# A change to a kernel

A Trainium2 kernel in raw Bass. Each change is traced through the code before it is run; then its result is given, and at the end why.

## The reference

~~~python
import numpy as np
import jax
import jax.numpy as jnp
def _softmax(x, axis=-1):
    return jax.nn.softmax(x, axis=axis)
def _gelu(x):
    return jax.nn.gelu(x, approximate=True)
def _silu(x):
    return jax.nn.silu(x)
def _sigmoid(x):
    return jax.nn.sigmoid(x)
def _layernorm(x, axis=-1, eps=1e-05):
    m = jnp.mean(x, axis=axis, keepdims=True)
    v = jnp.var(x, axis=axis, keepdims=True)
    return (x - m) / jnp.sqrt(v + eps)
def _scatter_add(tgt, idx, src, axis=0):
    return tgt.at[idx].add(src)
def _segment_sum(src, seg, n):
    return jax.ops.segment_sum(src, seg, n)
kernel_name = 'mk_rec_standalone_d1_rec_r8_cd14e1'
def setup_inputs(seed: int=0):
    np.random.seed(seed)
    _w = jnp.asarray
    def _rec_inputs():
        import jax
        import jax.numpy as jnp
        _rk = jax.random.key(seed)
        r_F = -7.10856e-05 + 0.999911 * jax.random.normal(jax.random.fold_in(_rk, 1), (2048, 64, 128), jnp.float32)
        return r_F
    r_F = _rec_inputs()
    def _L0_rec_setup():
        import jax, jax.numpy as jnp
        import numpy as np
        B, NF, D = (1024, 64, 128)
        key = jax.random.key(seed)
        k1, k2, k3, k4 = jax.random.split(key, 4)
        F = jax.random.normal(k1, (B, NF, D), dtype=jnp.float32)
        W = jax.random.normal(k2, (NF, NF, D), dtype=jnp.float32) * 0.05
        K_w = jax.random.normal(k3, (D, D), dtype=jnp.float32) * (1.0 / np.sqrt(D))
        Q_w = jax.random.normal(k4, (D, D), dtype=jnp.float32) * (1.0 / np.sqrt(D))
        return {'F': F, 'W': W, 'K_w': K_w, 'Q_w': Q_w}
    _L0_rec_all = _L0_rec_setup()
    _L0_rec_in = {k: v for k, v in _L0_rec_all.items() if k in ('W', 'K_w', 'Q_w')}
    del _L0_rec_all
    return {'r_F': r_F, 'L0_rec_W': _L0_rec_in['W'], 'L0_rec_K_w': _L0_rec_in['K_w'], 'L0_rec_Q_w': _L0_rec_in['Q_w']}
def reference(r_F, L0_rec_W, L0_rec_K_w, L0_rec_Q_w):
    import jax
    import jax.numpy as jnp
    def _L0_rec_ref(F, W, K_w, Q_w):
        import jax, jax.numpy as jnp
        import numpy as np
        B, NF, D = (1024, 64, 128)
        Kf = jnp.einsum('bjd,ed->bje', F, K_w)
        S = jnp.einsum('bid,bjd->bij', F, Kf)
        out = jnp.einsum('bij,ijd->bid', S, W)
        out = out + jnp.einsum('bid,ed->bie', F, Q_w)
        return out
    y = _L0_rec_ref(r_F, L0_rec_W, L0_rec_K_w, L0_rec_Q_w)
    return y
_drawn_inputs = setup_inputs
def setup_inputs(seed=0):
    import zlib
    import numpy as np
    out = dict(_drawn_inputs(seed))
    spreads = {}
    factors = {}
    for name, (base, spread) in spreads.items():
        noise = np.random.default_rng([zlib.crc32(name.encode()), seed]).standard_normal(out[name].shape)
        drawn = base * np.exp(spread * noise) if base else spread * noise
        out[name] = jnp.asarray(drawn.astype(out[name].dtype))
    for name, factor in factors.items():
        out[name] = (out[name] * factor).astype(out[name].dtype)
    return out
~~~

## The kernel

This version passes the check below.

~~~python
from contextlib import ExitStack
import concourse.bass as bass
from concourse import mybir
F32 = mybir.dt.float32
F32R = mybir.dt.float32r
ALU = mybir.AluOpType
COPY = mybir.ActivationFunctionType.Copy
P = 128
D = 128
N = 64
B = 2048
TILES = B // P
UNITS = 8
UB = P // UNITS
TOK = UB * N
KP = UB // 2
HALF = N // 2
IR = HALF // UNITS
BANK = 512
CK = BANK // (2 * N)
CHUNKS = UNITS * TOK // BANK
FIRST = 4
PIECES = FIRST * TOK // BANK
PAIRS = UNITS // 2
RING = 6
SPLIT = 3
OBUF = 5
WARM = 8
FILL = {2: 50}
FILL.update((t, 108) for t in range(3, TILES))
BOTH = [v for v in range(FIRST, TILES * UNITS) if v in (4, 5) or v >= UNITS and v % UNITS in (0, 4, 6)]
def build(nc, f_0, f_t, k_t, q_t, w, out):
    with ExitStack() as ctx:
        def sbuf(name, shape, dt=F32):
            return ctx.enter_context(nc.sbuf_tensor(name, shape, dt))
        def psum(name, shape):
            return ctx.enter_context(nc.psum_tensor(name, shape, F32))
        def sem(name):
            return ctx.enter_context(nc.semaphore(name))
        f_ring = sbuf("f_ring", [D, RING, 2, KP, 2, N])
        f_hi = sbuf("f_hi", [D, SPLIT, TOK], F32R)
        f_lo = sbuf("f_lo", [D, SPLIT, TOK], F32R)
        kf = sbuf("kf", [D, UNITS, KP, 2, N])
        s_t = sbuf("s_t", [P, HALF, P])
        w_sb = sbuf("w_sb", [P, HALF, D])
        q_out = sbuf("q_out", [D, 2, N, P])
        o_sb = sbuf("o_sb", [D, OBUF, 2, IR * P])
        k_raw, q_raw = s_t[:, 0, :], s_t[:, 1, :]
        k_hi = sbuf("k_hi", [D, D], F32R)
        k_lo = sbuf("k_lo", [D, D], F32R)
        q_hi = sbuf("q_hi", [D, D], F32R)
        q_lo = sbuf("q_lo", [D, D], F32R)
        zeros = f_hi[:, 2, 0:BANK]
        ps = psum("ps", [P, 8, BANK])
        f_half = [sem(f"f_half{n}") for n in range(4)]
        f_first = [sem(f"f_first{n}") for n in range(PIECES)]
        f_in = [sem(f"f_in{n}") for n in range(RING)]
        k_in, q_in, w_in = sem("k_in"), sem("q_in"), sem("w_in")
        o_stored = [sem(f"o_stored{n}") for n in range(OBUF)]
        zeros_done = sem("zeros_done")
        khi_done, klo_done = sem("khi_done"), sem("klo_done")
        qhi_done, qlo_done = sem("qhi_done"), sem("qlo_done")
        fhi_first, fhi_dve, flo_first = sem("fhi_first"), sem("fhi_dve"), sem("flo_first")
        fhi_done, flo_done = sem("fhi_done"), sem("flo_done")
        k_done, kf_copied = sem("k_done"), sem("kf_copied")
        q_done, q_copied = sem("q_done"), sem("q_copied")
        s_done, s_copied, s_copied_act = sem("s_done"), sem("s_copied"), sem("s_copied_act")
        o_done, out_done, out_half = sem("o_done"), sem("out_done"), sem("out_half")
        def wait(eng, semaphore, count):
            if count > 0:
                eng.wait_ge(semaphore, count)
        def f_cols(c):
            return f_ring[:, c // 4, c // 2 % 2, c % 2 * CK:(c % 2 + 1) * CK, :, :].rearrange("d k h i -> d (k h i)")
        def f_half_cols(h):
            return f_ring[:, 0, 0, h * (CK // 2):(h + 1) * (CK // 2), :, :].rearrange("d k h i -> d (k h i)")
        def half_cols(h):
            return slice(h * (BANK // 2), (h + 1) * (BANK // 2))
        def piece_cols(c):
            return slice(c % 2 * BANK, (c % 2 + 1) * BANK)
        def f_unit(v):
            return f_ring[:, v // 2 % RING, v % 2, :, :, :].rearrange("d k h i -> d (k h i)")
        def f_loads(v):
            return v // 2 // RING + (1 if v // 2 % RING >= 2 else 0)
        def scores_of(p):
            return ps[:, 2 * p:2 * p + 2, :].rearrange("p e (k s m) -> p s m (e k)", k=KP, s=2)
        def same_cols(p):
            return slice(2 * p * KP, 2 * (p + 1) * KP)
        def cross_cols(p):
            return slice(N + 2 * p * KP, N + 2 * (p + 1) * KP)
        def scores_of_unit(e):
            return ps[:, e, :].rearrange("p (k s m) -> p s m k", k=KP, s=2)
        def same_unit(e):
            return slice(e * KP, (e + 1) * KP)
        def cross_unit(e):
            return slice(N + e * KP, N + (e + 1) * KP)
        lower, upper = slice(0, N), slice(N, P)
        block = ctx.enter_context(nc.Block())
        @block.sync
        def _(sp):
            def load_half(h):
                sp.dma_start(f_half_cols(h), f_0[h // 2, :, half_cols(h % 2)]).then_inc(f_half[h], 16)
            def load_first(c):
                sp.dma_start(f_cols(c), f_0[c, :, :]).then_inc(f_first[c], 16)
            def load_f(p):
                sp.dma_start(f_ring[:, p % RING, :, :, :, :].rearrange("d u k h i -> d (u k h i)"),
                             f_t[p, :, :]).then_inc(f_in[p % RING], 16)
            def load_next(t, j):
                p = t * PAIRS + j + RING
                if p < TILES * PAIRS:
                    if j == 0:
                        sp.wait_ge(s_done, t * UNITS + 7)
                    else:
                        sp.wait_ge(s_done, t * UNITS + 2 * j + 2)
                        sp.wait_ge(k_done, (t + 1) * CHUNKS + 4 * j - 2)
                    load_f(p)
            def store(t, k):
                n = t * UNITS + k
                sp.wait_ge(out_done, n + 1)
                sp.dma_start(out[t, k, :, :],
                             o_sb[:, n % OBUF, :, :].rearrange("d s n -> d (s n)")).then_inc(o_stored[n % OBUF], 16)
            load_half(0)
            load_half(2)
            load_half(3)
            for c in range(2, PIECES):
                load_first(c)
            for p in range(2, RING):
                load_f(p)
            sp.dma_start(w_sb[:, :, :].rearrange("j m d -> j (m d)"), w).then_inc(w_in, 16)
            for t in range(TILES):
                if t >= 1:
                    for k in range(4, UNITS):
                        store(t - 1, k)
                for j in range(PAIRS):
                    load_next(t, j)
                if t < TILES - 1:
                    for k in range(4):
                        store(t, k)
            t = TILES - 1
            slot = t * UNITS % OBUF
            sp.wait_ge(out_half, 1)
            sp.dma_start(out[t, 0, :, 0:IR * P], o_sb[:, slot, 0, :]).then_inc(o_stored[slot], 16)
            sp.wait_ge(out_done, t * UNITS + 1)
            sp.dma_start(out[t, 0, :, IR * P:2 * IR * P], o_sb[:, slot, 1, :]).then_inc(o_stored[slot], 16)
            for k in range(1, UNITS):
                store(t, k)
            for n in range(OBUF):
                uses = len(range(n, TILES * UNITS, OBUF)) + (1 if n == slot else 0)
                sp.wait_ge(o_stored[n], 16 * uses)
        @block.scalar
        def _(act):
            def split_half(h):
                act.wait_ge(f_half[h], 16)
                nc.scalar.activation(f_hi[:, 0, half_cols(h)], f_half_cols(h), COPY).then_inc(fhi_first, 1)
            def split_first(c):
                act.wait_ge(f_first[c], 16)
                wait(act, q_done, 2 * (c // 2 - SPLIT) + 2)
                nc.scalar.activation(f_hi[:, c // 2 % SPLIT, piece_cols(c)], f_cols(c), COPY).then_inc(fhi_first, 1)
            def split_f(v):
                if v >= TILES * UNITS:
                    return
                act.wait_ge(f_in[v // 2 % RING], 16 * f_loads(v))
                act.wait_ge(q_done, 2 * (v - SPLIT) + 2)
                nc.scalar.activation(f_hi[:, v % SPLIT, :], f_unit(v), COPY).then_inc(fhi_done, 1)
            def copy_kf(t, c):
                act.wait_ge(k_done, t * CHUNKS + c + 1)
                nc.scalar.activation(kf[:, c // 2, c % 2 * CK:(c % 2 + 1) * CK, :, :].rearrange("d k h i -> d (k h i)"),
                                     ps[:, 2 * c % 8, :], COPY).then_inc(kf_copied, 1)
            def copy_q(t, c):
                act.wait_ge(q_done, t * CHUNKS + c + 1)
                if c == 0:
                    wait(act, out_done, (t - 1) * UNITS)
                at = c * CK
                nc.scalar.activation(
                    q_out[:, t % 2, :, :].rearrange("d i (h b) -> d i h b", h=2)[:, :, :, at:at + CK],
                    ps[:, (2 * c + 1) % 8, :].rearrange("d (k h i) -> d i h k", k=CK, h=2),
                    COPY).then_inc(q_copied, 1)
            def copy_s(t, p):
                act.wait_ge(s_done, t * UNITS + 2 * p + 2)
                src, same, cross = scores_of(p), same_cols(p), cross_cols(p)
                nc.scalar.activation(s_t[:, :, same], src[:, 0, :, :], COPY)
                nc.scalar.activation(s_t[upper, :, cross], src[lower, 1, :, :], COPY)
                nc.scalar.activation(s_t[lower, :, cross], src[upper, 1, :, :], COPY).then_inc(s_copied_act, 1)
            act.dma_start(k_raw, k_t).then_inc(k_in, 16)
            act.dma_start(f_half_cols(1), f_0[0, :, half_cols(1)]).then_inc(f_half[1], 16)
            act.dma_start(q_raw, q_t).then_inc(q_in, 16)
            act.wait_ge(k_in, 16)
            nc.scalar.activation(k_hi[:, :], k_raw, COPY).then_inc(khi_done, 1)
            split_half(0)
            split_half(1)
            act.wait_ge(q_in, 16)
            nc.scalar.activation(q_hi[:, :], q_raw, COPY).then_inc(qhi_done, 1)
            split_half(2)
            split_half(3)
            copy_kf(0, 0)
            copy_q(0, 0)
            split_first(3)
            copy_kf(0, 1)
            copy_q(0, 1)
            copy_kf(0, 2)
            split_first(5)
            copy_q(0, 2)
            copy_kf(0, 3)
            copy_q(0, 3)
            split_first(7)
            for c in range(4, CHUNKS):
                copy_kf(0, c)
                copy_q(0, c)
                if c == 7:
                    split_f(6)
                if c == 9:
                    split_f(7)
                if c == 13:
                    split_f(9)
            split_f(10)
            for t in range(1, TILES):
                copy_s(t - 1, 1)
                copy_s(t - 1, 3)
                for c in range(CHUNKS):
                    copy_kf(t, c)
                    copy_q(t, c)
                    if c % 4 == 1:
                        split_f(t * UNITS + 3 + c // 2)
                split_f((t + 1) * UNITS + 2)
            t, e = TILES - 1, UNITS - 1
            copy_s(t, 1)
            copy_s(t, 2)
            act.wait_ge(s_done, t * UNITS + e + 1)
            src, same, cross = scores_of_unit(e), same_unit(e), cross_unit(e)
            nc.scalar.activation(s_t[:, :, same], src[:, 0, :, :], COPY)
            nc.scalar.activation(s_t[upper, :, cross], src[lower, 1, :, :], COPY)
            nc.scalar.activation(s_t[lower, :, cross], src[upper, 1, :, :], COPY).then_inc(s_copied_act, 1)
        @block.vector
        def _(dve):
            def low_half(h):
                dve.wait_ge(fhi_first, h + 1)
                nc.vector.tensor_tensor(f_lo[:, 0, half_cols(h)], f_half_cols(h), f_hi[:, 0, half_cols(h)].bitcast(F32),
                                        ALU.subtract).then_inc(flo_first, 1)
            def low_piece(c):
                slot, cols = c // 2 % SPLIT, piece_cols(c)
                nc.vector.tensor_tensor(f_lo[:, slot, cols], f_cols(c), f_hi[:, slot, cols].bitcast(F32),
                                        ALU.subtract).then_inc(flo_first, 1)
            def low_first(c):
                dve.wait_ge(fhi_first, (c + 7) // 2)
                low_piece(c)
            def both_first(c):
                dve.wait_ge(f_first[c], 16)
                wait(dve, q_done, 2 * (c // 2 - SPLIT) + 2)
                if c == 4:
                    dve.wait_ge(k_done, 1)
                nc.vector.tensor_copy(f_hi[:, c // 2 % SPLIT, piece_cols(c)], f_cols(c)).then_inc(fhi_dve, 1)
                dve.wait_ge(fhi_dve, c // 2)
                low_piece(c)
            def low_unit(v):
                nc.vector.tensor_tensor(f_lo[:, v % SPLIT, :], f_unit(v), f_hi[:, v % SPLIT, :].bitcast(F32),
                                        ALU.subtract).then_inc(flo_done, 1)
            def low_f(v):
                if v >= TILES * UNITS:
                    return
                dve.wait_ge(fhi_done, sum(1 for x in range(FIRST, v + 1) if x not in BOTH))
                low_unit(v)
            def both_f(v):
                if v >= TILES * UNITS:
                    return
                dve.wait_ge(f_in[v // 2 % RING], 16 * f_loads(v))
                dve.wait_ge(q_done, 2 * (v - SPLIT) + 2)
                nc.vector.tensor_copy(f_hi[:, v % SPLIT, :], f_unit(v)).then_inc(fhi_dve, 1)
                dve.wait_ge(fhi_dve, 3 + sum(1 for x in BOTH if x <= v))
                low_unit(v)
            def copy_s(t, p):
                dve.wait_ge(s_done, t * UNITS + 2 * p + 2)
                src, same, cross = scores_of(p), same_cols(p), cross_cols(p)
                nc.vector.tensor_copy(s_t[:, :, same], src[:, 0, :, :])
                nc.vector.tensor_copy(s_t[upper, :, cross], src[lower, 1, :, :])
                nc.vector.tensor_copy(s_t[lower, :, cross], src[upper, 1, :, :]).then_inc(s_copied, 1)
            def sum_out(t, k):
                n = t * UNITS + k
                dve.wait_ge(o_done, n + 1)
                if k == 0:
                    dve.wait_ge(q_copied, (t + 1) * CHUNKS)
                again = 1 if n - OBUF == (TILES - 1) * UNITS else 0
                wait(dve, o_stored[n % OBUF], (n // OBUF + again) * 16)
                bank = 2 * k % 8
                nc.vector.tensor_tensor(
                    o_sb[:, n % OBUF, :, :], ps[:, bank:bank + 2, :],
                    q_out[:, t % 2, :, :].rearrange("d (s m) b -> d s (m b)", s=2)[:, :, k * IR * P:(k + 1) * IR * P],
                    ALU.add).then_inc(out_done, 1)
            def half_sum(k, half):
                t, bank = TILES - 1, 2 * k % 8
                n = t * UNITS + k
                return nc.vector.tensor_tensor(
                    o_sb[:, n % OBUF, half, :], ps[:, bank + half, :],
                    q_out[:, t % 2, half * HALF + k * IR:half * HALF + (k + 1) * IR, :].rearrange("d m b -> d (m b)"),
                    ALU.add)
            nc.vector.memset(zeros.bitcast(F32), 0.0).then_inc(zeros_done, 1)
            dve.wait_ge(khi_done, 1)
            nc.vector.tensor_tensor(k_lo[:, :], k_raw, k_hi[:, :].bitcast(F32),
                                    ALU.subtract).then_inc(klo_done, 1)
            low_half(0)
            low_half(1)
            dve.wait_ge(qhi_done, 1)
            nc.vector.tensor_tensor(q_lo[:, :], q_raw, q_hi[:, :].bitcast(F32),
                                    ALU.subtract).then_inc(qlo_done, 1)
            low_half(2)
            low_half(3)
            for c in range(2, PIECES, 2):
                both_first(c)
                low_first(c + 1)
            both_f(4)
            both_f(5)
            low_f(6)
            low_f(7)
            both_f(8)
            low_f(9)
            for t in range(TILES - 1):
                v = (t + 1) * UNITS
                copy_s(t, 0)
                low_f(v + 2)
                copy_s(t, 2)
                low_f(v + 3)
                both_f(v + 4)
                low_f(v + 5)
                both_f(v + 6)
                low_f(v + 7)
                both_f(v + 8)
                low_f(v + 9)
                for k in range(UNITS):
                    sum_out(t, k)
            t = TILES - 1
            copy_s(t, 0)
            e = UNITS - 2
            dve.wait_ge(s_done, t * UNITS + e + 1)
            src, same, cross = scores_of_unit(e), same_unit(e), cross_unit(e)
            nc.vector.tensor_copy(s_t[:, :, same], src[:, 0, :, :])
            nc.vector.tensor_copy(s_t[upper, :, cross], src[lower, 1, :, :])
            nc.vector.tensor_copy(s_t[lower, :, cross], src[upper, 1, :, :]).then_inc(s_copied, 1)
            n = t * UNITS
            dve.wait_ge(o_done, n + 1)
            dve.wait_ge(q_copied, TILES * CHUNKS)
            dve.wait_ge(o_stored[n % OBUF], n // OBUF * 16)
            half_sum(0, 0).then_inc(out_half, 1)
            half_sum(0, 1).then_inc(out_done, 1)
            for k in range(1, UNITS):
                sum_out(t, k)
        @block.tensor
        def _(pe):
            def three(dst, w_hi, w_lo, hi, lo):
                nc.tensor.matmul(dst, w_hi[:, :], hi, start=True, stop=False)
                nc.tensor.matmul(dst, w_hi[:, :], lo, start=False, stop=False)
                return nc.tensor.matmul(dst, w_lo[:, :], hi, start=False, stop=True)
            def k_product(c):
                three(ps[:, 2 * c % 8, :], k_hi, k_lo, f_hi[:, c // 2 % SPLIT, piece_cols(c)],
                      f_lo[:, c // 2 % SPLIT, piece_cols(c)]).then_inc(k_done, 1)
            def q_product(c):
                three(ps[:, (2 * c + 1) % 8, :], q_hi, q_lo, f_hi[:, c // 2 % SPLIT, piece_cols(c)],
                      f_lo[:, c // 2 % SPLIT, piece_cols(c)]).then_inc(q_done, 1)
            def k_halves(c):
                for h in range(2):
                    pe.wait_ge(flo_first, 2 * c + h + 1)
                    ins = three(ps[:, 2 * c, half_cols(h)], k_hi, k_lo, f_hi[:, 0, half_cols(2 * c + h)],
                                f_lo[:, 0, half_cols(2 * c + h)])
                ins.then_inc(k_done, 1)
            def project(t):
                for c in range(CHUNKS):
                    n = t * CHUNKS + c
                    if n < 2:
                        k_halves(n)
                        if n == 0:
                            pe.wait_ge(qlo_done, 1)
                        q_product(n)
                        continue
                    if n < PIECES:
                        pe.wait_ge(flo_first, n + 3)
                    elif n % 2 == 0:
                        pe.wait_ge(flo_done, n // 2 - FIRST + 1)
                    if c >= 4:
                        pe.wait_ge(kf_copied, n - 3)
                    elif t >= 1:
                        pe.wait_ge(s_copied_act if c % 2 else s_copied, (t - 1) * 2 + c // 2 + 1)
                    k_product(n)
                    if c >= 4:
                        pe.wait_ge(q_copied, n - 3)
                    q_product(n)
                    for x in range(FILL.get(t, 0) * c // CHUNKS, FILL.get(t, 0) * (c + 1) // CHUNKS):
                        pe.wait_ge(zeros_done, 1)
            def scores(t, e):
                v = t * UNITS + e
                for k in range(KP):
                    for h in range(2):
                        rows = f_ring[:, v // 2 % RING, v % 2, k, h, :].rearrange("d (s m) -> d s m", s=2)
                        if h:
                            rows = rows[:, ::-1, :]
                        ins = nc.tensor.matmul(ps[h * N:(h + 1) * N, e, k * N:(k + 1) * N],
                                               kf[:, e, k, h, :], rows, start=True, stop=True)
                ins.then_inc(s_done, 1)
            def scores_tile(t):
                for e in range(UNITS):
                    if t == 0:
                        pe.wait_ge(kf_copied, max(2 * e + 2, 13 + e // 2))
                        if e % 2:
                            pe.wait_ge(q_copied, 13 + e // 2)
                    elif e % 2 == 0:
                        pe.wait_ge(out_done, (t - 1) * UNITS + 5 + e // 2)
                    scores(t, e)
            def row_block(t, k):
                bank = 2 * k % 8
                for x in range(IR):
                    m = k * IR + x
                    for s in range(2):
                        half = slice(s * N, (s + 1) * N)
                        cols = s_t[half, m, :].rearrange("p (h b) -> p h b", h=2)
                        if s:
                            cols = cols[:, ::-1, :]
                        ins = nc.tensor.matmul(ps[:, bank + s, x * P:(x + 1) * P], w_sb[half, m, :], cols,
                                               start=True, stop=True)
                ins.then_inc(o_done, 1)
            def rows_tile(t):
                if t == 0:
                    pe.wait_ge(w_in, 16)
                if t == TILES - 1:
                    pe.wait_ge(s_copied, 2 * t + 2)
                    pe.wait_ge(s_copied_act, 2 * t + 3)
                for k in range(UNITS):
                    if k >= 4:
                        pe.wait_ge(out_done, t * UNITS + k - 3)
                    elif t < TILES - 1:
                        pe.wait_ge(kf_copied, (t + 1) * CHUNKS + 13 + k)
                        pe.wait_ge(q_copied, (t + 1) * CHUNKS + 13 + k)
                    row_block(t, k)
            pe.wait_ge(zeros_done, 1)
            for n in range(WARM):
                nc.tensor.matmul(ps[:, 0, :], zeros[:, 0:P], zeros, start=True, stop=True)
            pe.wait_ge(klo_done, 1)
            project(0)
            for t in range(TILES):
                scores_tile(t)
                if t < TILES - 1:
                    project(t + 1)
                rows_tile(t)
def kernel(r_F, L0_rec_W, L0_rec_K_w, L0_rec_Q_w):
    import numpy as np
    import concourse.bacc as bacc
    from concourse.bass_utils import run_bass_kernel_spmd
    f = np.asarray(r_F).reshape(B // (2 * UB), 2 * TOK, D)
    arrays = {
        "f_0": np.ascontiguousarray(f[:2].reshape(PIECES, BANK, D).transpose(0, 2, 1)),
        "f_t": np.ascontiguousarray(f.transpose(0, 2, 1)),
        "k_t": np.ascontiguousarray(np.asarray(L0_rec_K_w).T),
        "q_t": np.ascontiguousarray(np.asarray(L0_rec_Q_w).T),
        "w": np.ascontiguousarray(np.asarray(L0_rec_W).reshape(2, HALF, N, D).transpose(0, 2, 1, 3)).reshape(P, HALF * D),
    }
    nc = bacc.Bacc("TRN2", target_bir_lowering=False, num_devices=1, dynamic_dma_scratch_size=1024)
    args = [nc.dram_tensor(n, a.shape, F32, kind="ExternalInput").ap() for n, a in arrays.items()]
    out = nc.dram_tensor("out", (TILES, UNITS, D, 2 * IR * P), F32, kind="ExternalOutput").ap()
    build(nc, *args, out)
    r = run_bass_kernel_spmd(nc, [arrays], core_ids=[0])
    o = np.asarray(r.results[0]["out"]).reshape(TILES, UNITS, D, 2, IR, 2, N)
    return np.ascontiguousarray(o.transpose(0, 6, 5, 3, 1, 4, 2)).reshape(B, N, D)
~~~

## The check

Each version is built for the chip and then run in the instruction-level simulator with its race detector on. The run must end, and the outputs must be finite and agree with the reference within bounds. A version can fail by a data race, a semaphore race, a deadlock, NaN or inf, wrong values, a read of memory that it has not written, or a refusal by the build. The simulator fills memory that was never written with NaN and refuses most reads of bytes that still belong to an earlier tile.

## Change 1, to the kernel above

~~~diff
--- before.py
+++ after.py
@@ -25,11 +25,13 @@
 RING = 6
 SPLIT = 3
 OBUF = 5
-WARM = 8
-FILL = {2: 50}
+WARM = 6
+HALVES = (TILES - 2, UNITS - 1)
+HALVED = HALVES[0] * UNITS + HALVES[1]
+FILL = {1: 0, 2: 50}
 FILL.update((t, 108) for t in range(3, TILES))
 BOTH = [v for v in range(FIRST, TILES * UNITS) if v in (4, 5) or v >= UNITS and v % UNITS in (0, 4, 6)]
-def build(nc, f_0, f_t, k_t, q_t, w, out):
+def build(nc, f_t, k_t, q_t, w, out):
     with ExitStack() as ctx:
         def sbuf(name, shape, dt=F32):
             return ctx.enter_context(nc.sbuf_tensor(name, shape, dt))
@@ -51,9 +53,10 @@
         q_hi = sbuf("q_hi", [D, D], F32R)
         q_lo = sbuf("q_lo", [D, D], F32R)
         zeros = f_hi[:, 2, 0:BANK]
+        s_last = f_ring[:, RING - 2:RING, :, :, :, :].rearrange("d r u k h i -> d (r u k h i)").rearrange(
+            "p (m b) -> p m b", b=P)
         ps = psum("ps", [P, 8, BANK])
-        f_half = [sem(f"f_half{n}") for n in range(4)]
-        f_first = [sem(f"f_first{n}") for n in range(PIECES)]
+        f_piece, f_second = [sem("f_piece0"), sem("f_piece1")], sem("f_second")
         f_in = [sem(f"f_in{n}") for n in range(RING)]
         k_in, q_in, w_in = sem("k_in"), sem("q_in"), sem("w_in")
         o_stored = [sem(f"o_stored{n}") for n in range(OBUF)]
@@ -65,7 +68,8 @@
         k_done, kf_copied = sem("k_done"), sem("kf_copied")
         q_done, q_copied = sem("q_done"), sem("q_copied")
         s_done, s_copied, s_copied_act = sem("s_done"), sem("s_copied"), sem("s_copied_act")
-        o_done, out_done, out_half = sem("o_done"), sem("out_done"), sem("out_half")
+        o_done, out_done = sem("o_done"), sem("out_done")
+        o_half, out_half = sem("o_half"), sem("out_half")
         def wait(eng, semaphore, count):
             if count > 0:
                 eng.wait_ge(semaphore, count)
@@ -80,15 +84,27 @@
         def f_unit(v):
             return f_ring[:, v // 2 % RING, v % 2, :, :, :].rearrange("d k h i -> d (k h i)")
         def f_loads(v):
-            return v // 2 // RING + (1 if v // 2 % RING >= 2 else 0)
-        def scores_of(p):
-            return ps[:, 2 * p:2 * p + 2, :].rearrange("p e (k s m) -> p s m (e k)", k=KP, s=2)
+            return v // 2 // RING + (1 if v // 2 % RING else 0)
+        def wait_first(eng, c):
+            if c < 2:
+                eng.wait_ge(f_piece[c], 16)
+            elif c < 4:
+                eng.wait_ge(f_second, 16)
+            else:
+                eng.wait_ge(f_in[1], 16)
+        def score_bank(t, e):
+            return (e + (6 if t == TILES - 1 else 0)) % 8
+        def scores_of(t, p):
+            bank = score_bank(t, 2 * p)
+            return ps[:, bank:bank + 2, :].rearrange("p e (k s m) -> p s m (e k)", k=KP, s=2)
+        def scores_in(t):
+            return s_last if t == TILES - 1 else s_t
         def same_cols(p):
             return slice(2 * p * KP, 2 * (p + 1) * KP)
         def cross_cols(p):
             return slice(N + 2 * p * KP, N + 2 * (p + 1) * KP)
         def scores_of_unit(e):
-            return ps[:, e, :].rearrange("p (k s m) -> p s m k", k=KP, s=2)
+            return ps[:, score_bank(TILES - 1, e), :].rearrange("p (k s m) -> p s m k", k=KP, s=2)
         def same_unit(e):
             return slice(e * KP, (e + 1) * KP)
         def cross_unit(e):
@@ -97,10 +113,8 @@
         block = ctx.enter_context(nc.Block())
         @block.sync
         def _(sp):
-            def load_half(h):
-                sp.dma_start(f_half_cols(h), f_0[h // 2, :, half_cols(h % 2)]).then_inc(f_half[h], 16)
-            def load_first(c):
-                sp.dma_start(f_cols(c), f_0[c, :, :]).then_inc(f_first[c], 16)
+            def load_piece(c):
+                sp.dma_start(f_cols(c), f_t[0, :, c * BANK:(c + 1) * BANK]).then_inc(f_piece[c], 16)
             def load_f(p):
                 sp.dma_start(f_ring[:, p % RING, :, :, :, :].rearrange("d u k h i -> d (u k h i)"),
                              f_t[p, :, :]).then_inc(f_in[p % RING], 16)
@@ -115,15 +129,19 @@
                     load_f(p)
             def store(t, k):
                 n = t * UNITS + k
+                if (t, k) == HALVES:
+                    for x, done in enumerate((out_half, out_done)):
+                        sp.wait_ge(done, 1 if x == 0 else n + 1)
+                        sp.dma_start(out[t, k, :, x * BANK:(x + 1) * BANK],
+                                     o_sb[:, n % OBUF, x, :]).then_inc(o_stored[n % OBUF], 16)
+                    return
                 sp.wait_ge(out_done, n + 1)
                 sp.dma_start(out[t, k, :, :],
                              o_sb[:, n % OBUF, :, :].rearrange("d s n -> d (s n)")).then_inc(o_stored[n % OBUF], 16)
-            load_half(0)
-            load_half(2)
-            load_half(3)
-            for c in range(2, PIECES):
-                load_first(c)
-            for p in range(2, RING):
+            load_piece(0)
+            load_piece(1)
+            sp.dma_start(f_unit(1), f_t[0, :, TOK:2 * TOK]).then_inc(f_second, 16)
+            for p in range(1, RING):
                 load_f(p)
             sp.dma_start(w_sb[:, :, :].rearrange("j m d -> j (m d)"), w).then_inc(w_in, 16)
             for t in range(TILES):
@@ -132,27 +150,20 @@
                         store(t - 1, k)
                 for j in range(PAIRS):
                     load_next(t, j)
-                if t < TILES - 1:
-                    for k in range(4):
-                        store(t, k)
-            t = TILES - 1
-            slot = t * UNITS % OBUF
-            sp.wait_ge(out_half, 1)
-            sp.dma_start(out[t, 0, :, 0:IR * P], o_sb[:, slot, 0, :]).then_inc(o_stored[slot], 16)
-            sp.wait_ge(out_done, t * UNITS + 1)
-            sp.dma_start(out[t, 0, :, IR * P:2 * IR * P], o_sb[:, slot, 1, :]).then_inc(o_stored[slot], 16)
-            for k in range(1, UNITS):
-                store(t, k)
+                for k in range(4):
+                    store(t, k)
+            for k in range(4, UNITS):
+                store(TILES - 1, k)
             for n in range(OBUF):
-                uses = len(range(n, TILES * UNITS, OBUF)) + (1 if n == slot else 0)
+                uses = len(range(n, TILES * UNITS, OBUF)) + (1 if n == HALVED % OBUF else 0)
                 sp.wait_ge(o_stored[n], 16 * uses)
         @block.scalar
         def _(act):
             def split_half(h):
-                act.wait_ge(f_half[h], 16)
+                wait_first(act, h // 2)
                 nc.scalar.activation(f_hi[:, 0, half_cols(h)], f_half_cols(h), COPY).then_inc(fhi_first, 1)
             def split_first(c):
-                act.wait_ge(f_first[c], 16)
+                wait_first(act, c)
                 wait(act, q_done, 2 * (c // 2 - SPLIT) + 2)
                 nc.scalar.activation(f_hi[:, c // 2 % SPLIT, piece_cols(c)], f_cols(c), COPY).then_inc(fhi_first, 1)
             def split_f(v):
@@ -176,12 +187,11 @@
                     COPY).then_inc(q_copied, 1)
             def copy_s(t, p):
                 act.wait_ge(s_done, t * UNITS + 2 * p + 2)
-                src, same, cross = scores_of(p), same_cols(p), cross_cols(p)
-                nc.scalar.activation(s_t[:, :, same], src[:, 0, :, :], COPY)
-                nc.scalar.activation(s_t[upper, :, cross], src[lower, 1, :, :], COPY)
-                nc.scalar.activation(s_t[lower, :, cross], src[upper, 1, :, :], COPY).then_inc(s_copied_act, 1)
+                src, dst, same, cross = scores_of(t, p), scores_in(t), same_cols(p), cross_cols(p)
+                nc.scalar.activation(dst[:, :, same], src[:, 0, :, :], COPY)
+                nc.scalar.activation(dst[upper, :, cross], src[lower, 1, :, :], COPY)
+                nc.scalar.activation(dst[lower, :, cross], src[upper, 1, :, :], COPY).then_inc(s_copied_act, 1)
             act.dma_start(k_raw, k_t).then_inc(k_in, 16)
-            act.dma_start(f_half_cols(1), f_0[0, :, half_cols(1)]).then_inc(f_half[1], 16)
             act.dma_start(q_raw, q_t).then_inc(q_in, 16)
             act.wait_ge(k_in, 16)
             nc.scalar.activation(k_hi[:, :], k_raw, COPY).then_inc(khi_done, 1)
@@ -226,9 +236,9 @@
             copy_s(t, 2)
             act.wait_ge(s_done, t * UNITS + e + 1)
             src, same, cross = scores_of_unit(e), same_unit(e), cross_unit(e)
-            nc.scalar.activation(s_t[:, :, same], src[:, 0, :, :], COPY)
-            nc.scalar.activation(s_t[upper, :, cross], src[lower, 1, :, :], COPY)
-            nc.scalar.activation(s_t[lower, :, cross], src[upper, 1, :, :], COPY).then_inc(s_copied_act, 1)
+            nc.scalar.activation(s_last[:, :, same], src[:, 0, :, :], COPY)
+            nc.scalar.activation(s_last[upper, :, cross], src[lower, 1, :, :], COPY)
+            nc.scalar.activation(s_last[lower, :, cross], src[upper, 1, :, :], COPY).then_inc(s_copied_act, 1)
         @block.vector
         def _(dve):
             def low_half(h):
@@ -243,7 +253,7 @@
                 dve.wait_ge(fhi_first, (c + 7) // 2)
                 low_piece(c)
             def both_first(c):
-                dve.wait_ge(f_first[c], 16)
+                wait_first(dve, c)
                 wait(dve, q_done, 2 * (c // 2 - SPLIT) + 2)
                 if c == 4:
                     dve.wait_ge(k_done, 1)
@@ -268,29 +278,33 @@
                 low_unit(v)
             def copy_s(t, p):
                 dve.wait_ge(s_done, t * UNITS + 2 * p + 2)
-                src, same, cross = scores_of(p), same_cols(p), cross_cols(p)
-                nc.vector.tensor_copy(s_t[:, :, same], src[:, 0, :, :])
-                nc.vector.tensor_copy(s_t[upper, :, cross], src[lower, 1, :, :])
-                nc.vector.tensor_copy(s_t[lower, :, cross], src[upper, 1, :, :]).then_inc(s_copied, 1)
+                src, dst, same, cross = scores_of(t, p), scores_in(t), same_cols(p), cross_cols(p)
+                nc.vector.tensor_copy(dst[:, :, same], src[:, 0, :, :])
+                nc.vector.tensor_copy(dst[upper, :, cross], src[lower, 1, :, :])
+                nc.vector.tensor_copy(dst[lower, :, cross], src[upper, 1, :, :]).then_inc(s_copied, 1)
             def sum_out(t, k):
                 n = t * UNITS + k
                 dve.wait_ge(o_done, n + 1)
                 if k == 0:
                     dve.wait_ge(q_copied, (t + 1) * CHUNKS)
-                again = 1 if n - OBUF == (TILES - 1) * UNITS else 0
+                again = 1 if n - OBUF == HALVED else 0
                 wait(dve, o_stored[n % OBUF], (n // OBUF + again) * 16)
                 bank = 2 * k % 8
                 nc.vector.tensor_tensor(
                     o_sb[:, n % OBUF, :, :], ps[:, bank:bank + 2, :],
                     q_out[:, t % 2, :, :].rearrange("d (s m) b -> d s (m b)", s=2)[:, :, k * IR * P:(k + 1) * IR * P],
                     ALU.add).then_inc(out_done, 1)
-            def half_sum(k, half):
-                t, bank = TILES - 1, 2 * k % 8
-                n = t * UNITS + k
-                return nc.vector.tensor_tensor(
-                    o_sb[:, n % OBUF, half, :], ps[:, bank + half, :],
-                    q_out[:, t % 2, half * HALF + k * IR:half * HALF + (k + 1) * IR, :].rearrange("d m b -> d (m b)"),
-                    ALU.add)
+            def sum_halves(t, k):
+                n, bank = t * UNITS + k, 2 * k % 8
+                dve.wait_ge(o_stored[n % OBUF], n // OBUF * 16)
+                for x in range(2):
+                    dve.wait_ge(o_half if x == 0 else o_done, 1 if x == 0 else n + 1)
+                    nc.vector.tensor_tensor(
+                        o_sb[:, n % OBUF, x, :].rearrange("d (s b) -> d s b", s=2),
+                        ps[:, bank:bank + 2, x * 2 * P:(x + 1) * 2 * P],
+                        q_out[:, t % 2, :, :].rearrange("d (s m) b -> d s (m b)", s=2)[
+                            :, :, (k * IR + 2 * x) * P:(k * IR + 2 * x + 2) * P],
+                        ALU.add).then_inc(out_half if x == 0 else out_done, 1)
             nc.vector.memset(zeros.bitcast(F32), 0.0).then_inc(zeros_done, 1)
             dve.wait_ge(khi_done, 1)
             nc.vector.tensor_tensor(k_lo[:, :], k_raw, k_hi[:, :].bitcast(F32),
@@ -324,22 +338,18 @@
                 both_f(v + 8)
                 low_f(v + 9)
                 for k in range(UNITS):
-                    sum_out(t, k)
+                    if (t, k) != HALVES:
+                        sum_out(t, k)
             t = TILES - 1
             copy_s(t, 0)
             e = UNITS - 2
             dve.wait_ge(s_done, t * UNITS + e + 1)
             src, same, cross = scores_of_unit(e), same_unit(e), cross_unit(e)
-            nc.vector.tensor_copy(s_t[:, :, same], src[:, 0, :, :])
-            nc.vector.tensor_copy(s_t[upper, :, cross], src[lower, 1, :, :])
-            nc.vector.tensor_copy(s_t[lower, :, cross], src[upper, 1, :, :]).then_inc(s_copied, 1)
-            n = t * UNITS
-            dve.wait_ge(o_done, n + 1)
-            dve.wait_ge(q_copied, TILES * CHUNKS)
-            dve.wait_ge(o_stored[n % OBUF], n // OBUF * 16)
-            half_sum(0, 0).then_inc(out_half, 1)
-            half_sum(0, 1).then_inc(out_done, 1)
-            for k in range(1, UNITS):
+            nc.vector.tensor_copy(s_last[:, :, same], src[:, 0, :, :])
+            nc.vector.tensor_copy(s_last[upper, :, cross], src[lower, 1, :, :])
+            nc.vector.tensor_copy(s_last[lower, :, cross], src[upper, 1, :, :]).then_inc(s_copied, 1)
+            sum_halves(*HALVES)
+            for k in range(UNITS):
                 sum_out(t, k)
         @block.tensor
         def _(pe):
@@ -354,10 +364,14 @@
                 three(ps[:, (2 * c + 1) % 8, :], q_hi, q_lo, f_hi[:, c // 2 % SPLIT, piece_cols(c)],
                       f_lo[:, c // 2 % SPLIT, piece_cols(c)]).then_inc(q_done, 1)
             def k_halves(c):
-                for h in range(2):
-                    pe.wait_ge(flo_first, 2 * c + h + 1)
-                    ins = three(ps[:, 2 * c, half_cols(h)], k_hi, k_lo, f_hi[:, 0, half_cols(2 * c + h)],
-                                f_lo[:, 0, half_cols(2 * c + h)])
+                for h in range(2 * c, 2 * c + 2):
+                    dst, cols = ps[:, 2 * c, half_cols(h % 2)], half_cols(h)
+                    pe.wait_ge(fhi_first, h + 1)
+                    nc.tensor.matmul(dst, k_hi[:, :], f_hi[:, 0, cols], start=True, stop=False)
+                    pe.wait_ge(klo_done, 1)
+                    nc.tensor.matmul(dst, k_lo[:, :], f_hi[:, 0, cols], start=False, stop=False)
+                    pe.wait_ge(flo_first, h + 1)
+                    ins = nc.tensor.matmul(dst, k_hi[:, :], f_lo[:, 0, cols], start=False, stop=True)
                 ins.then_inc(k_done, 1)
             def project(t):
                 for c in range(CHUNKS):
@@ -389,7 +403,7 @@
                         rows = f_ring[:, v // 2 % RING, v % 2, k, h, :].rearrange("d (s m) -> d s m", s=2)
                         if h:
                             rows = rows[:, ::-1, :]
-                        ins = nc.tensor.matmul(ps[h * N:(h + 1) * N, e, k * N:(k + 1) * N],
+                        ins = nc.tensor.matmul(ps[h * N:(h + 1) * N, score_bank(t, e), k * N:(k + 1) * N],
                                                kf[:, e, k, h, :], rows, start=True, stop=True)
                 ins.then_inc(s_done, 1)
             def scores_tile(t):
@@ -399,7 +413,7 @@
                         if e % 2:
                             pe.wait_ge(q_copied, 13 + e // 2)
                     elif e % 2 == 0:
-                        pe.wait_ge(out_done, (t - 1) * UNITS + 5 + e // 2)
+                        pe.wait_ge(out_done, (t - 1) * UNITS + (4 if t == TILES - 1 else 5) + e // 2)
                     scores(t, e)
             def row_block(t, k):
                 bank = 2 * k % 8
@@ -407,42 +421,50 @@
                     m = k * IR + x
                     for s in range(2):
                         half = slice(s * N, (s + 1) * N)
-                        cols = s_t[half, m, :].rearrange("p (h b) -> p h b", h=2)
+                        cols = scores_in(t)[half, m, :].rearrange("p (h b) -> p h b", h=2)
                         if s:
                             cols = cols[:, ::-1, :]
                         ins = nc.tensor.matmul(ps[:, bank + s, x * P:(x + 1) * P], w_sb[half, m, :], cols,
                                                start=True, stop=True)
+                    if (t, k) == HALVES and x == 1:
+                        ins.then_inc(o_half, 1)
                 ins.then_inc(o_done, 1)
             def rows_tile(t):
                 if t == 0:
                     pe.wait_ge(w_in, 16)
-                if t == TILES - 1:
-                    pe.wait_ge(s_copied, 2 * t + 2)
-                    pe.wait_ge(s_copied_act, 2 * t + 3)
-                for k in range(UNITS):
-                    if k >= 4:
-                        pe.wait_ge(out_done, t * UNITS + k - 3)
-                    elif t < TILES - 1:
+                for k in range(UNITS if t < TILES - 2 else UNITS - 1):
+                    if k < 4:
                         pe.wait_ge(kf_copied, (t + 1) * CHUNKS + 13 + k)
                         pe.wait_ge(q_copied, (t + 1) * CHUNKS + 13 + k)
+                    else:
+                        pe.wait_ge(out_done, t * UNITS + k - 3)
+                    row_block(t, k)
+            def rows_end():
+                t = TILES - 1
+                pe.wait_ge(s_copied, 2 * t + 1)
+                row_block(*HALVES)
+                pe.wait_ge(s_copied, 2 * t + 2)
+                pe.wait_ge(s_copied_act, 2 * t + 3)
+                for k in range(UNITS):
+                    if k >= 3:
+                        pe.wait_ge(out_done, t * UNITS + k - 3)
                     row_block(t, k)
             pe.wait_ge(zeros_done, 1)
             for n in range(WARM):
                 nc.tensor.matmul(ps[:, 0, :], zeros[:, 0:P], zeros, start=True, stop=True)
-            pe.wait_ge(klo_done, 1)
             project(0)
             for t in range(TILES):
                 scores_tile(t)
                 if t < TILES - 1:
                     project(t + 1)
-                rows_tile(t)
+                    rows_tile(t)
+            rows_end()
 def kernel(r_F, L0_rec_W, L0_rec_K_w, L0_rec_Q_w):
     import numpy as np
     import concourse.bacc as bacc
     from concourse.bass_utils import run_bass_kernel_spmd
     f = np.asarray(r_F).reshape(B // (2 * UB), 2 * TOK, D)
     arrays = {
-        "f_0": np.ascontiguousarray(f[:2].reshape(PIECES, BANK, D).transpose(0, 2, 1)),
         "f_t": np.ascontiguousarray(f.transpose(0, 2, 1)),
         "k_t": np.ascontiguousarray(np.asarray(L0_rec_K_w).T),
         "q_t": np.ascontiguousarray(np.asarray(L0_rec_Q_w).T),
@@ -453,5 +475,7 @@
     out = nc.dram_tensor("out", (TILES, UNITS, D, 2 * IR * P), F32, kind="ExternalOutput").ap()
     build(nc, *args, out)
     r = run_bass_kernel_spmd(nc, [arrays], core_ids=[0])
-    o = np.asarray(r.results[0]["out"]).reshape(TILES, UNITS, D, 2, IR, 2, N)
+    o = np.array(r.results[0]["out"])
+    o[HALVES] = o[HALVES].reshape(D, 2, 2, IR // 2 * P).transpose(0, 2, 1, 3).reshape(D, -1)
+    o = o.reshape(TILES, UNITS, D, 2, IR, 2, N)
     return np.ascontiguousarray(o.transpose(0, 6, 5, 3, 1, 4, 2)).reshape(B, N, D)
~~~

### Trace

1. Hunks in order.
   - Constants: WARM 8 to 6, HALVES=(14,7), HALVED=119, FILL gains key 1; f_0 is dropped.
   - New view s_last over f_ring slots 4 and 5. f_half/f_first become f_piece[0..1] and f_second, plus f_in[1]; o_half is new.
   - f_loads: the +1 now applies to slots 1..5. score_bank rotates tile 15's banks by 6.
   - SP: loads of pieces 0 and 1, unit 1, then pairs 1..5; unit (14,7) is stored in two halves.
   - ACT/DVE: score copies of tile 15 go to s_last; sum_halves is new.
   - PE: k_halves is reordered, scores_tile's wait for t=15 is lowered by one, rows of (14,7) move after scores(15), and rows_end is new.
   - Host: o[HALVES] is permuted.

2. Sizes. TILES=16, UB=16, TOK=1024, KP=8, HALF=32, IR=4, CHUNKS=16, PAIRS=4, PIECES=8. One f_ring slot is 2*8*2*64=2048 fp32; two slots are 4096 = 32*128, so s_last is [128,32,128], like s_t. Slots 4..5 are contiguous, so the merge is legal. No buffer grows.

3. Initial loads. f_cols(c) is slot c//4, unit c//2%2, half c%2. Pieces 0 and 1 fill unit 0; f_t[0,:,1024:2048] fills unit 1; pair 1 fills slot 1 whole. wait_first maps c=0,1 to f_piece, 2,3 to f_second, 4..7 to f_in[1]. Split halves 0,1 wait on piece 0 and 2,3 on piece 1, by h//2. f_cols(0) columns in order k,h,i equal f_t's first 512 columns, as f_0 did.

4. f_loads. Slot 0's pair 0 uses other semaphores, so pair 6 gives f_in[0]=16: v=12, 6//6=1, +0 gives 1. Slot 1: pair 1 is load one, and pair 7 (v=14) gives 1+1=2. Slot 2: pair 2 (v=4) gives 1. Can two loads share one semaphore in flight? Pair p+6 is issued only after s_done of pair p, whose data passed earlier waits. For slot 1, pair 7 is issued after s_done>=4 and k_done>=18; scores of units 2,3 depend on kf from pieces 4..7, which waited on f_in[1]>=16.

5. k_halves. The first matmul needs k_hi and f_hi. PE waits fhi_first>=h+1; ACT issues k_hi before split_half(0), and ACT is strict FIFO. The khi write is followed by the f_hi write whose increment fires on completion; both are on ACT, and the later one completes after the earlier in its in-order pipe. Does the detector accept that k_hi is visible? The existing `fhi_first` counting already rests on in-order completions on ACT. klo_done, waited for before the second matmul, covers k_hi for the rest through DVE. In the first matmul, k_hi is ordered only by that queue completion; the same kind of order serves the three copies of copy_s, where only the last increments. k_lo times f_hi then f_lo: the sum order alone changes. flo_first>=h+1 precedes f_lo. q_product(0) waits qlo_done, and f_lo half 1 is covered by k_halves(0).

6. Half-column groups in bank 0: h=0 start clears the bank's bits and finishes its group before h=1 starts. Data stays. WARM writes the same bank from PE, in order. The zeros live in f_hi slot 2, and both_first(4) writes them after k_done>=1, which follows WARM on PE. The ldweights of zeros likewise precede.

7. Are slots 4 and 5 free for s_last? Pairs are 0..63; tile 15 is pairs 60..63, slots 0,1,2,3. Slots 4 and 5 last hold pairs 58, 59 (tile 14, units 116..119). load_next goes to p<64, so no later load lands there. Readers: split/low of units 116..119 and scores(14,4..7). First writer is copy_s(15,0) on DVE after s_done>=122, so PE has finished scores(14). ACT's split and DVE's low of units 116..119 feed projections of tile 14, which precede scores(14) on PE. Ordered through flo_done and s_done.

8. score_bank(15,e)=(e+6)%8: e=0,1 use banks 6,7; e=2,3 use 0,1; e=4,5 use 2,3; e=6,7 use 4,5. Pairs stay contiguous: bank 6:8, 0:2, 2:4, 4:6. Before this, row_block(14,k) for k=0..6 used banks 0-1,2-3,4-5,6-7,0-1,2-3,4-5. So banks 6,7 were last used by k=3, and k=7 is deferred. scores_tile(15) waits at e=0: out_done >= 14*8+4=116, sums through k=3. e=2: 117, k=4 in banks 0,1. e=4: 118, k=5. e=6: 119, k=6. The sums up to n=118 give out_done 119. All satisfied, each exactly.

9. kf for tile 15 was projected by project(15) before rows_tile(14), whose k<4 waits are kf_copied>=15*16+13+k, up to 256, all copied. Banks: project(15)'s chunks 12..15 fill banks 0..7; row_block k waits chunk 12+k's copies, banks 2k,2k+1. Good. k=4..6 wait out_done>=112+k-3, i.e. 113..115, the sums of k=0..2 in the same banks.

10. project(15) waits on s_copied for (t-1)*2+c//2+1: tile 14 copies, unchanged banks. In rows_tile(14), which semaphore covers s_t of tile 14? project(15)'s c=0..3 waits reach s_copied>=30 and s_copied_act>=30, so all four pair copies are done.

11. Tile 15 copies: DVE copy_s(15,0) makes s_copied 31; unit 6 gives 32. ACT copy_s(15,1) gives 31, copy_s(15,2) 32, unit 7 33. scores_of_unit(6) uses bank 4, and unit 7 bank 5. Unit 6 and 7 copies read different banks, ACT and DVE. Does PE write bank 5 (scores e=7) while DVE reads bank 4? Different banks.

12. rows_end: wait s_copied>=31, so banks 6,7 (scores 0,1) are drained; row_block(14,7) writes bank 14%8=6,7 from s_t. s_t still holds tile 14, since tile 15 writes go to s_last. The q_out for t=14 is slot 0; was it overwritten? Tile 15 writes slot 1. q_copied for tile 14 is covered by sum_out(14,0)'s wait on DVE.

13. o_half: ins at x==1 is the s=1 matmul; then x=2,3 continue writing banks 6 and 7 while DVE, in sum_halves x=0, reads `ps[:, bank:bank + 2, x * 2 * P:(x + 1) * 2 * P]`, columns 0..255 of banks 6 and 7. Is that a PSUM bank conflict? PE has two more x, four matmuls, into the same banks at columns 256..511, with only o_half>=1 before the DVE read. Nothing makes PE wait. The Trainium skill on PSUM says two engines on one bank and quadrant collide even at disjoint columns, and that guarding must be per bank × quadrant, not per address. All 128 partitions are written by each matmul.

14. Could another wait delay the DVE read past x=3? Its waits are o_stored[119%5=4]>=23*16 (uses n=4..114 are 23) and o_half>=1. sum x=1 alone waits o_done>=120. PE goes straight on with matmuls. The o_stored wait is long met normally. So overlap is unordered and near certain. The removed half_sum read whole separate banks, but after o_done; that gave no such exposure. A checker of bytes alone would see no overlap: PE columns 256..511 against DVE 0..255. The check, however, names a PSUM bank conflict among the races.

15. Remaining places. rows_end k=0..2 use banks 0..5, drained by s_copied>=32 and s_copied_act>=33. k=3, banks 6,7, waits out_done>=120: sum_halves x=1 done, and x=0 earlier on DVE. k=7 waits 124. o_sb slots: n=124 reuses slot 4 and waits (24+1)*16=400 with again=1, matching 25 stores (23 plus two). Final uses for slot 4: 25+1=26 by n=4..124. Slot 4 stores of n=119 are both counted.

16. SP order: store(14,7) is in t=15's k=4..7, after load_next with none left; no cycle. sum_halves' layout is x-major, s, then two m's; the host's reshape (D,2,2,256).transpose(0,2,1,3) restores s, x. np.array makes it writable, and o[14,7] is a [D,1024] view assigned properly.

17. Weighing: loads, counts, bank rotation and host order close. What stays open is step 13: DVE reads banks 6,7 while PE still writes them, ordered by nothing. It occurs on practically every schedule, since four matmuls follow the increment with no wait. The forecast is a data race in the form of a PSUM bank conflict; the residual doubt is whether the accesses are judged by bank or by bytes.

Verdict before the run: it fails with a data race (chance of passing: 30 in 100).

### Result

The version failed with a data race.

~~~text
PsumBankConflict: PSUM bank conflict (core 0): DVE READ(ps) and the earlier PE WRITE(ps) both use PSUM bank 6, partitions 0-31, and nothing orders them: the earlier instruction is PE instruction #4555 and engine DVE is only synchronized with PE instructions through #4552.
Prior Instruction I-9707 :  PE Matmult out=[dt.float32@ps_set+3456:[[4096, 128], [1, 128]]] in=[dt.float32@s_t_set+3968:[[4096, 64], [1, 128]], dt.float32@w_sb_set+3968:[[4096, 64], [1, 128]]] start_tensor_calc=True stop_tensor_calc=True tile_size=(64, 128) tile_position=(0, 0) 
Current Instruction I-2828 : DVE TensorTensor wait:S[o_half]>=1 out=[dt.float32@o_sb_set+4096:[[5120, 128], [1, 512]]] in=[dt.float32@ps_set+3072:[[4096, 128], [512, 2], [1, 256]], dt.float32@q_out_set+3584:[[16384, 128], [4096, 2], [1, 256]]] op=AluOpType.add  update:S[out_half]++1
~~~

## Trying a fix

Step 13 found it. The DVE read of `ps_set+3072` is the first half sum on bank 6, released by `o_half` at PE #4552; PE #4555 writes `ps_set+3456`, the x=3, s=0 block. The halves must be split by bank, through the matmuls, sum and host layout.

~~~diff
--- before.py
+++ after.py
@@ -301,8 +301,7 @@
                     dve.wait_ge(o_half if x == 0 else o_done, 1 if x == 0 else n + 1)
                     nc.vector.tensor_tensor(
-                        o_sb[:, n % OBUF, x, :].rearrange("d (s b) -> d s b", s=2),
-                        ps[:, bank:bank + 2, x * 2 * P:(x + 1) * 2 * P],
-                        q_out[:, t % 2, :, :].rearrange("d (s m) b -> d s (m b)", s=2)[
-                            :, :, (k * IR + 2 * x) * P:(k * IR + 2 * x + 2) * P],
+                        o_sb[:, n % OBUF, x, :],
+                        ps[:, bank + x, :],
+                        q_out[:, t % 2, x * HALF + k * IR:x * HALF + (k + 1) * IR, :].rearrange("d m b -> d (m b)"),
                         ALU.add).then_inc(out_half if x == 0 else out_done, 1)
             nc.vector.memset(zeros.bitcast(F32), 0.0).then_inc(zeros_done, 1)
@@ -418,14 +417,16 @@
             def row_block(t, k):
                 bank = 2 * k % 8
-                for x in range(IR):
+                order = [(x, s) for x in range(IR) for s in range(2)]
+                if (t, k) == HALVES:
+                    order = [(x, s) for s in range(2) for x in range(IR)]
+                for x, s in order:
                     m = k * IR + x
-                    for s in range(2):
-                        half = slice(s * N, (s + 1) * N)
-                        cols = scores_in(t)[half, m, :].rearrange("p (h b) -> p h b", h=2)
-                        if s:
-                            cols = cols[:, ::-1, :]
-                        ins = nc.tensor.matmul(ps[:, bank + s, x * P:(x + 1) * P], w_sb[half, m, :], cols,
-                                               start=True, stop=True)
-                    if (t, k) == HALVES and x == 1:
+                    half = slice(s * N, (s + 1) * N)
+                    cols = scores_in(t)[half, m, :].rearrange("p (h b) -> p h b", h=2)
+                    if s:
+                        cols = cols[:, ::-1, :]
+                    ins = nc.tensor.matmul(ps[:, bank + s, x * P:(x + 1) * P], w_sb[half, m, :], cols,
+                                           start=True, stop=True)
+                    if (t, k) == HALVES and (x, s) == (IR - 1, 0):
                         ins.then_inc(o_half, 1)
                 ins.then_inc(o_done, 1)
@@ -477,5 +478,4 @@
     r = run_bass_kernel_spmd(nc, [arrays], core_ids=[0])
     o = np.array(r.results[0]["out"])
-    o[HALVES] = o[HALVES].reshape(D, 2, 2, IR // 2 * P).transpose(0, 2, 1, 3).reshape(D, -1)
     o = o.reshape(TILES, UNITS, D, 2, IR, 2, N)
     return np.ascontiguousarray(o.transpose(0, 6, 5, 3, 1, 4, 2)).reshape(B, N, D)
~~~

`o_half` now follows the last write to bank 6, so the first sum reads bank 6 while PE writes only bank 7; the second waits for `o_done`. Each half is one s block, already in the host's normal order, so the permutation goes. Counts stay the same. The new risk is a layout slip; a later fault in `rows_end` could also have been hidden, though its waits and slot 4's 25 stores check out. Chance of passing: 91 in 100.

The patched version passed the check.

The run confirms that the simulator finds no conflict and the values agree; the patched version was not run on a chip. The patch cures the fault: the increment still follows the fourth of eight matmuls, so the overlap stays, and only the split by columns is given up. "PE writes only bank 7" is false: PE may go on to `row_block(15, 0)` to `row_block(15, 2)`, in banks 0 to 5, still clear of bank 6.

## Why change 1 failed

The rule is the one on the Trainium skill's PSUM page: two engines must be ordered per bank and quadrant, not per address. Before the change, `half_sum` ran after `dve.wait_ge(o_done, n + 1)`, so every matmul of the block came before either read.

That page measures a TensorE write overlapping a VectorE read on trn2 as `PSUM_COLLISION` with wrong reads, so a run on a chip can meet that error and wrong values if the accesses overlap in time (not run).

The trace in hindsight. The forecast was right, by the real cause: step 13 named the banks, the columns and the four matmuls after the increment.

Step 16 is false in "after load_next with none left": at t = 15 the loop issues `store(t - 1, k)` before `load_next`, whose p is at least 66; harmless.

Steps 14 and 17 claim too much in "near certain" and "practically every schedule": DVE copies unit 6 between the `s_copied` 31 that releases the block and `sum_halves`. Missing order is certain; overlap in time is not shown. Step 14 is also false in "names a PSUM bank conflict among the races": the check as printed lists a data race and a semaphore race and does not name a bank conflict.

The message settles step 17's doubt: banks are judged, not bytes. Step 5's `k_hi` order rested on ACT's queue; its lines stand in the patched version, whose pass settles it for the simulator only.

To carry over. When a change signals a consumer part-way through a block of matmuls, check which PSUM banks and quadrants the remaining matmuls still write; disjoint columns of the same bank do not make the early read safe.
